# A change to a kernel

A Trainium2 kernel in raw Bass. Each change is traced through the code before it is run; then its result is given, and at the end why.

## The inputs

From the reference program:

~~~python
kernel_name = 'mk_flamingo_gated_d2_seqx_r8_112fb4'
~~~

The reference program's inputs, by name, type and shape:

~~~text
x: float32 [64, 64, 128]
ctx_1024: float32 [64, 64, 128]
g_xattn: float32 [2]
g_ffn: float32 [2]
L0_xattn_wq: float32 [128, 128]
L0_xattn_wk: float32 [128, 128]
L0_xattn_wv: float32 [128, 128]
L0_xattn_wo_w: float32 [128, 128]
L0_xattn_wo_b: float32 [128]
L0_ffn_gate_w: float32 [64, 128]
L0_ffn_gate_bias: float32 [64]
L0_ffn_Wg: float32 [64, 88, 128]
L0_ffn_Wu: float32 [64, 88, 128]
L0_ffn_Wd: float32 [64, 128, 88]
L0_ffn_Sg: float32 [176, 128]
L0_ffn_Su: float32 [176, 128]
L0_ffn_Sd: float32 [128, 176]
L1_xattn_W_q: float32 [128, 128]
L1_xattn_b_q: float32 [128]
L1_xattn_W_k: float32 [128, 128]
L1_xattn_b_k: float32 [128]
L1_xattn_W_v: float32 [128, 128]
L1_xattn_b_v: float32 [128]
L1_xattn_W_o: float32 [128, 128]
L1_xattn_b_o: float32 [128]
L1_ffn_Wg: float32 [128, 8]
L1_ffn_W1: float32 [8, 128, 512]
L1_ffn_b1: float32 [8, 512]
L1_ffn_W2: float32 [8, 512, 128]
L1_ffn_b2: float32 [8, 128]
~~~

## The kernel

This version passes the check below. Parts that the changes do not touch are left out, as marked.

~~~python
import numpy as np
from contextlib import ExitStack
import concourse.bass as bass
from concourse import mybir
ALU = mybir.AluOpType
ACT = mybir.ActivationFunctionType
AX = mybir.AxisListType
F32 = mybir.dt.float32
F32R = mybir.dt.float32r
BF16 = mybir.dt.bfloat16
I32 = mybir.dt.int32
U32 = mybir.dt.uint32
P = 128
BATCH, SEQ, D = 64, 64, 128
# ... lines 15 to 28 left out
TILES = TOK // P
TOPK0 = 8
HALVES = 2
# ... lines 32 to 34 left out
BLOCKS = TOK // HALVES * TOPK0 // P + E0
# ... lines 36 to 39 left out
NB = 4
SHB = TILES // 2
HRTB = BLOCKS // NB
RTB = HALVES * HRTB
NBT = SHB + RTB
XR = 3
YR = 2
PICK_AT = 4
SHIFT_AT = HRTB + 4
COMBINE_AT = HRTB + 8
# ... lines 50 to 117 left out
def build(nc, A, out):
    x_dram = A["x"].rearrange("b s d -> (b s) d").rearrange("(t p) d -> p t d", p=P)
    out_dram = out.rearrange("b s d -> (b s) d").rearrange("(t p) d -> p t d", p=P)
    with ExitStack() as ctx:
# ... lines 122 to 128 left out
        xs = nc.dram_tensor("expert_rows", (ROWS, D), I32).ap()
        flat = xs.rearrange("r d -> (r d)")
        ys = nc.dram_tensor("expert_results", (HALVES * BLOCKS * P, D), I32).ap()
        xs1 = nc.dram_tensor("expert_rows1", (ROWS1, D), I32).ap()
        flat1 = xs1.rearrange("r d -> (r d)")
        ys1 = nc.dram_tensor("expert_results1", (NBLOCKS1 * P, D), I32).ap()
# ... lines 135 to 153 left out
        xg1 = sb("xg1", [P, XR, NB, P])
        xgT1 = sb("xgT1", [P, 2, NB, P])
        yb1 = sb("yb1", [P, YR, NB, P])
        chosen = sb("chosen", [P, TILES, TOPK1, E1])
        picked = sb("picked", [P, HTILES, TOPK1, E1])
        filler = sb("filler", [P, (E0 + 2) * WROW - E1 * W1ROW - WRING * W1C - (XR + 2 + YR) * NB * P - TILES * TOPK1 * E1 * 3 // 2 - 4 * TOPK0 * P])
# ... lines 160 to 172 left out
        tabT = sb("tails", [1, HALVES * E0], I32)
# ... lines 174 to 187 left out
        tabs1 = sb("tabs1", [1, 2 * E1 + 2 * NBLOCKS1], I32)
# ... lines 189 to 209 left out
        with nc.sbuf_tensor("arena", [P, 6144], F32) as arena:
# ... lines 211 to 216 left out
            xg = arena[:, 0:1536].rearrange("p (u b d) -> p u b d", u=XR, b=NB)
# ... lines 218 to 221 left out
            yb = arena[:, 4992:6016].rearrange("p (u b d) -> p u b d", u=YR, b=NB)
# ... lines 223 to 227 left out
        tabs = sb("tabs", [P, 1024], I32)
# ... lines 229 to 254 left out
        s_load = [sem(f"rows_loaded{i}") for i in range(XR)]
        s_store = [sem(f"rows_stored{i}") for i in range(YR)]
        s_gath = [sem(f"rows_gathered{i}") for i in range(4)]
        b_xt, b_xtc, b_gu, b_act, b_h = sem("blk_xt"), sem("blk_xt_copied"), sem("blk_gate_up"), sem("blk_act"), sem("blk_hid")
        b_ht, b_htc, b_y, b_yc = sem("blk_ht"), sem("blk_ht_copied"), sem("blk_down"), sem("blk_y_copied")
# ... lines 260 to 266 left out
        l_y, l_yc, l_comb = sem("late_down"), sem("late_y_copied"), sem("late_combined")
        s_setup, s_half = sem("identities_made"), sem("half_made")
        def layer_semaphores(L):
            names = (
                "weights", "prep",
                "stats", "varp", "rstd", "neg", "xn", "xt", "xt_copied", "kp", "k_masked", "qp", "q_done", "vp", "v_masked",
                "scores", "max_done", "shifted", "probs", "pt", "pt_copied", "op", "rden", "o_done",
                "at", "at_copied", "y", "resid", "stats2", "varp2", "rstd2", "neg2", "xn2", "x2t", "x2t_copied",
                "lg", "lg_read", "sig", "route", "chain")
            names += (
                ("tanh", "k_read", "k_added", "q_read"),
                ("bias_row", "a2v"))[L]
            S = {name: sem(f"{name}{L}") for name in names}
            S["ctx"] = [sem(f"ctx_loaded{L}_{i}") for i in range(2)]
            if L == 1:
                S["k_read"], S["q_read"] = S["k_masked"], S["q_done"]
            return S
        layers = [layer_semaphores(0), layer_semaphores(1)]
        block = ctx.enter_context(nc.Block())
        def has_group(j):
            return [0 <= j - lag < GROUPS for lag in range(LAGS)]
        def registers(eng, table, at, n, top):
            _, values = nc.values_load_multi_w_load_instructions(
                table[:, at:at + n], engines=(eng.engine,), min_val=0, max_val=top,
                skip_runtime_bounds_check_because="the table holds clamped block numbers")
            return values
        def slots(step, steps):
            for j in range(steps):
                step(j, *has_group(j))
        @block.sync
        def _(sp):
            sp.dma_start(cst[:], A["cst"]).then_inc(s_const, 16)
            sp.dma_start(blk[:], A["sel0"]).then_inc(s_const, 16)
            sp.dma_start(blk1[:], A["sel1"]).then_inc(s_const, 16)
            def small(L, S):
                pre = f"L{L}_"
                if L == 0:
                    sp.dma_start(gates[:, 0:2], A["g_xattn"].rearrange("(a n) -> a n", a=1).to_broadcast([P, 2])).then_inc(S["weights"], 16)
                    sp.dma_start(gates[:, 2:4], A["g_ffn"].rearrange("(a n) -> a n", a=1).to_broadcast([P, 2])).then_inc(S["weights"], 16)
                for n, s in enumerate(("q", "k")):
                    src = A[pre + "w" + s]
                    sp.dma_start(wqk[:, n, 0:src.shape[1]], src).then_inc(S["weights"], 16)
                sp.dma_start(wv[:], A[pre + "wv"]).then_inc(S["weights"], 16)
                sp.dma_start(wo[:], A[pre + "wo"]).then_inc(S["weights"], 16)
                r = A[pre + "router"]
                sp.dma_start(wr[:, 0:r.shape[1]], r).then_inc(S["weights"], 16)
                sp.dma_start(brow[:, 0, :], A[pre + "bo"].rearrange("(a n) -> a n", a=1).to_broadcast([P, P])).then_inc(S["weights"], 16)
                if L == 0:
                    sp.dma_start(brow[:, 1, 0:E0], A["L0_ffn_gate_bias"].rearrange("(a n) -> a n", a=1).to_broadcast([P, E0])).then_inc(S["weights"], 16)
                else:
                    sp.dma_start(bcol[:, 2:3], A["L1_bv"].rearrange("(n a) -> n a", a=1)).then_inc(S["weights"], 16)
                    sp.dma_start(bcol[:, 0:1], A["L1_bq"].rearrange("(n a) -> n a", a=1)).then_inc(S["weights"], 16)
                    sp.dma_start(bcol[:, 1:2], A["L1_bk"].rearrange("(n a) -> n a", a=1)).then_inc(S["weights"], 16)
            def load_x(first_part, last_part):
                tiles = TOK // P // 4
                for t in range(first_part * tiles, last_part * tiles, tiles):
                    sp.dma_start(x[:, t * P:(t + tiles) * P].rearrange("p (t d) -> p t d", d=P),
                                 x_dram[:, t:t + tiles, :]).then_inc(s_x[t // tiles], 16)
            mixed = A["mix0"].rearrange("p (c w) -> p c w", w=CW[0])
            def load_piece(e, c, times, q, r, n):
                experts, chunks = slice(e, e + 16 * (times - 1) + 1, 16), slice(c, c + 11 * (times - 1) + 1, 11)
                for half in range(2):
                    sp.dma_start(wexp[:, experts, half * I0 + q:half * I0 + q + n], mixed[:, chunks, half * P + r:half * P + r + n]).then_inc(s_wexp, 16)
                sp.dma_start(wexp[q:q + n, experts, 2 * I0:WROW], mixed[r:r + n, chunks, 2 * P:3 * P]).then_inc(s_wexp, 16)
            def load_experts():
                starts = sorted(set(range(0, PERIOD, I0)) | set(range(0, PERIOD, P)))
                for n, (i, k) in enumerate(zip(starts, starts[1:] + [PERIOD])):
                    sp.wait_ge(layers[0]["vp"], n // 3 + 1)
                    load_piece(i // I0, i // P, 5 if k <= SHARED else 4, i % I0, i % P, k - i)
            def load_mixture():
                mixed1 = A["mix1"].rearrange("p (e c a n) -> p e c a n", e=E1, c=FC, a=2)
                for e in range(E1):
                    sp.wait_ge(layers[1]["vp"], e + 1)
                    for a, at in ((0, 0), (1, W2C)):
                        sp.dma_start(wx[:, e, at:at + F1].rearrange("p (c n) -> p c n", c=FC), mixed1[:, e, :, a, :]).then_inc(s_ffw, 16)
                sp.dma_start(wx[:, :, F1:F1 + FC], A["b1"].rearrange("p (e c) -> p e c", e=E1)).then_inc(s_ffw, 16)
                for e in range(E1):
                    sp.dma_start(wx[:, e, W2B:W1ROW], A["L1_ffn_b2"][e:e + 1, :].to_broadcast([P, P])).then_inc(s_ffw, 16)
            def zero_late_tails(h):
                sp.wait_ge(l_tab, (1, 4)[h])
# ... lines 347 to 352 stand in the diff
                rows[m] = registers(sp, tabR1, m * NB, NB, (ROWS1 - P) * D)
                for b in range(NB):
                    sp.dma_start(xg1[:, m % XR, b, :].bitcast(I32), flat1[bass.ds(rows[m][b], P * D)].rearrange("(p d) -> p d", d=D)).then_inc(s_load[m % XR], 16)
            def zero_tails(first_tail, n):
                for at in registers(sp, tabT, first_tail, n, (ROWS - DUMMIES * P - P) * D):
                    sp.dma_start(flat[bass.ds(at, P * D)].rearrange("(p d) -> p d", d=D), zero[:].bitcast(I32)).then_inc(s_tail[first_tail // E0], 16)
            rows = {}
            def load_rows(m):
                if m >= XR:
                    sp.wait_ge(b_xt, SHB + m - XR + 1)
                rows[m] = registers(sp, tabR, m * NB, NB, (ROWS - P) * D)
                for b in range(NB):
                    sp.dma_start(xg[:, m % XR, b, :].bitcast(I32), flat[bass.ds(rows[m][b], P * D)].rearrange("(p d) -> p d", d=D)).then_inc(s_load[m % XR], 16)
            load_x(0, 1)
            small(0, layers[0])
            load_x(1, 4)
            load_experts()
            sp.wait_ge(s_setup, 8)
            for h in range(HALVES):
                for i in range(DUMMIES):
                    at = h * HROWS + E0 * CAP + i * P
                    sp.dma_start(xs[at:at + P, :], zero[:].bitcast(I32)).then_inc(s_pad, 16)
                for i in range(E1):
                    at = h * HROWS1 + E1 * CAP + i * P
                    sp.dma_start(xs1[at:at + P, :], zero[:].bitcast(I32)).then_inc(s_pad, 16)
            for h in range(HALVES):
                sp.wait_ge(s_tab, h + 1)
                for e in range(0, E0, 4):
                    zero_tails(h * E0 + e, 4)
            sp.wait_ge(s_pad, HALVES * (DUMMIES + E1) * 16)
            sp.wait_ge(s_tail[0], E0 * 16)
            sp.wait_ge(s_scat[0], HTILES * TOPK0 * 16)
# ... lines 385 to 396 stand in the diff
                sp.wait_ge(l_tab, (3, 6)[h])
                sp.wait_ge(s_tail[h], (E0 + E1) * 16)
                sp.wait_ge(s_scat[h], HTILES * (TOPK0 + TOPK1) * 16)
                for m in range(h * BATCHES1, (h + 1) * BATCHES1):
                    load_late_rows(m)
            for t in range(0, TILES, FTILES):
                sp.wait_ge(l_comb, (t + FTILES) * TOPK1)
                sp.dma_start(out_dram[:, t:t + FTILES, :],
                             x[:, t * P:(t + FTILES) * P].rearrange("p (t d) -> p t d", d=P)).then_inc(s_out, 16)
            sp.wait_ge(s_out, TILES // FTILES * 16)
        N_SMALL = [9 * 16, 9 * 16]
        N_MIX = (2 * E1 + 1 + E1) * 16
        N_EXP = 26 * 3 * 16
        STORED = [[((h * HRTB - u + YR - 1) // YR) * 16 for u in range(YR)] for h in range(1, HALVES + 1)]
        STORED1 = [[STORED[1][u] + ((h * BATCHES1 - u + YR - 1) // YR) * 16 for u in range(YR)] for h in range(1, HALVES + 1)]
        @block.tensor
        def _(pe):
            ident = cst[:, C_ID:C_ID + P]
            def attention(L):
                S = layers[L]
                pe.wait_ge(s_setup, 8)
                pe.wait_ge(S["weights"], N_SMALL[L])
                if L:
                    pe.matmul(w2[0:1, 384:512], bcol[:, 2:3], wo[:], start=True, stop=True).then_inc(S["bias_row"], 1)
                    pe.wait_ge(S["prep"], 1)
                row = crow[0:1, :] if L else brow[0:1, 0, :]
                mask, totals, bases = ((masks, total, base), (masks1, total1, base1))[L]
                masked, summed, ranked, keyed = ((s_mask, s_cum, s_rank, s_key), (l_mask, l_cum, l_rank, l_slot))[L]
                def step(j, f, m, v, b, r, k):
                    F, M, V, B, R, K = j, j - 1, j - 2, j - 3, j - 4, j - 5
                    EL = (E0, E1)[L]
                    def scores():
                        pe.wait_ge(S["q_done"], M + 1)
                        pe.wait_ge(S["k_masked"], M + 1)
                        if M:
                            pe.wait_ge(S["probs"], M * 4)
                        for half in range(2):
                            for side in range(2):
                                for u in range(4):
                                    rows = slice(32 * u, 32 * u + 32)
                                    bb = half * 2 + side
                                    out = score[u][side * SEQ:(side + 1) * SEQ, half * 256:(half + 1) * 256]
                                    mm = pe.matmul(out, qT[rows, M % 2, bb * SEQ:(bb + 1) * SEQ], km[rows, M % 2, bb, :, :],
                                                   start=half == 0, stop=False, skip_group_check=True)
                                    if L and half and side:
                                        mm.then_inc(S["scores"], 1)
                        if L == 0:
                            for u in range(4):
                                pe.matmul(score[u][:, :], idb[:], band[:].unsqueeze(1).to_broadcast([P, 8, 64]),
                                          start=False, stop=False, skip_group_check=True).then_inc(S["scores"], 1)
                    def shift(u):
                        pe.wait_ge(S["max_done"], M * 4 + (u + 1))
                        pe.matmul(score[u][:, :], idr[:], nmax[:, u, :].unsqueeze(2).to_broadcast([P, 8, 64]),
                                  start=False, stop=True, skip_group_check=True).then_inc(S["shifted"], 1)
                    def turn(u):
                        pe.wait_ge(S["probs"], V * 4 + (u + 1))
                        w = (w0, w3, w3, w3)[u]
                        if u == 0:
                            pe.wait_ge(S["q_read"], min(j, GROUPS))
                        if u == 1 and r:
                            pe.wait_ge(S["lg_read"], R + 1)
                        for bb in range(GB):
                            mm = pe.transpose(w[:, bb * P:(bb + 1) * P], work[:, u, bb * P:(bb + 1) * P], ident)
                        mm.then_inc(S["pt"], 1)
                    def values(u):
                        pe.wait_ge(S["pt_copied"], V * 4 + (u + 1))
                        if u == 0:
                            pe.wait_ge(S["v_masked"], V + 1)
                        if u % 2 == 0 and V * 2 + u // 2:
                            pe.wait_ge(S["o_done"], V * 2 + u // 2)
                        for pair in range(4):
                            h = u * 4 + pair % 2 * 2
                            at = pair // 2 * 8 * VW + (u % 2 * 4 + pair % 2 * 2) * VW
                            for b2 in range(2):
                                mm = pe.matmul(w2[b2 * SEQ:(b2 + 1) * SEQ, at:at + 2 * VW],
                                               work2[:, u % 2, pair * P + b2 * SEQ:pair * P + (b2 + 1) * SEQ],
                                               vm[:, V % 3, pair // 2 * 2 + b2, h:h + 2, :], start=True, stop=True,
                                               skip_group_check=True)
                        mm.then_inc(S["op"], 1)
                    def turn_x():
# ... lines 477 to 597 left out
            def experts():
# ... lines 599 to 602 left out
                def turn_rows(n):
                    m = n - SHB
                    if m >= 0:
                        pe.wait_ge(s_load[m % XR], (m // XR + 1) * NB * 16)
                    if n > 1:
                        pe.wait_ge(b_xtc, n - 1)
                    for b in range(NB if m >= 0 else 2):
                        mm = pe.transpose(bank[n % 2][:, b * P:(b + 1) * P], xg[:, m % XR, b, :] if m >= 0 else xn2all[:, 2 * n + b, :], ident)
                    mm.then_inc(b_xt, 1)
                def gate_up(n):
                    m = n - SHB
# ... lines 614 to 634 left out
                def down(n):
                    m = n - SHB
                    pe.wait_ge(b_htc, n + 1)
                    if n:
                        pe.wait_ge(b_yc, n)
# ... lines 640 to 655 left out
            def late_experts():
# ... lines 657 to 660 left out
                def turn_rows(m):
                    pe.wait_ge(s_load[m % XR], (RTB // XR + m // XR + 1) * NB * 16)
                    if m > 1:
                        pe.wait_ge(l_xtc, m - 1)
                    for b in range(NB):
                        mm = pe.transpose(bank[m % 2][:, b * P:(b + 1) * P], xg1[:, m % XR, b, :], ident)
# ... lines 667 to 706 left out
        def _(act):
            def attention(L):
# ... lines 709 to 712 left out
                if L:
                    act.wait_ge(b_y, NBT)
                    for u in range(YR):
                        act.wait_ge(s_store[u], STORED[1][u])
# ... lines 717 to 750 left out
                    def copy_xn():
                        act.wait_ge(S["xt"], F + 1)
                        act.activation(xnT[:, F % 2, :], w0[:, 0:GTOK], ACT.Copy).then_inc(S["xt_copied"], 1)
                    def mask_keys():
                        if L == 0:
                            act.wait_ge(S["k_added"], F + 1)
                        else:
                            act.wait_ge(S["kp"], F + 1)
                            if F == 0:
                                act.wait_ge(S["prep"], 1)
                        for h in range(4):
                            if L == 0:
                                a = act.activation(km[:, F % 2, :, h, :], kr[:].rearrange("p (b s) -> p b s", s=SEQ), ACT.Copy,
                                                   scale=cst[:, C_HM + h:C_HM + h + 1])
                            else:
                                a = act.activation(km[:, F % 2, :, h, :], w0[:, 0:GTOK].rearrange("p (b s) -> p b s", s=SEQ), ACT.Identity,
                                                   bias=bk4[:, h:h + 1], scale=cst[:, C_HM + h:C_HM + h + 1])
                        a.then_inc(S["k_masked"], 1)
                    def norm2_apply():
                        act.wait_ge(S["neg2"], B + 1)
                        if L and B == 0:
                            act.wait_ge(s_comb, HTILES * TOPK0)
                        for t in range(2):
                            a = act.activation(xn2all[:, B * 2 + t, :],
                                               x[:, B * GTOK + t * P:B * GTOK + (t + 1) * P], ACT.Identity,
                                               bias=nm2[:, t:t + 1], scale=rs2[:, t:t + 1])
                        a.then_inc(S["xn2"], 1)
                    def copy_xn2():
                        if R:
                            act.wait_ge(S["lg"], R)
                        act.wait_ge(S["x2t"], R + 1)
                        act.activation(ysb[:, 0:GTOK], w3[:, 0:GTOK], ACT.Copy).then_inc(S["x2t_copied"], 1)
                    def read_logits():
                        if R:
                            act.wait_ge(S["route"] if L else S["sig"], (R - 1) * 4 + 1)
                        act.wait_ge(S["lg"], R + 1)
                        if L == 0:
                            act.activation(sg[:], w3[:, 2 * P:2 * P + 2 * E0], ACT.Exp, scale=-1.0).then_inc(S["lg_read"], 1)
                        else:
                            act.activation(sg[:, 0:2 * E1], w3[:, 2 * P:2 * P + 2 * E1], ACT.Copy).then_inc(S["lg_read"], 1)
                    def exp_logits():
                        act.wait_ge(S["sig"], R * 2 + 2)
                        act.activation(sc[:, 0:2 * E1], choice[:, 0:2 * E1], ACT.Exp).then_inc(S["a2v"], 1)
                    if f and 0 < j < GROUPS - 1:
                        act.wait_ge(S["kp"], j)
                        load_context(j + 1)
                    if v: copy_turned(0)
                    if r: copy_xn2()
                    if f: norm_apply()
                    if r: read_logits()
                    if f: mask_values()
                    if v: copy_turned(1)
                    if b: copy_attn()
                    if m: exps(0)
                    if r and L: exp_logits()
                    if f: copy_xn()
                    if v: copy_turned(2)
                    if m: exps(1)
                    if f and L: mask_keys()
                    if v: copy_turned(3)
                    if m: exps(2)
                    if f and L == 0: mask_keys()
                    if b: norm2_apply()
                    if m: exps(3)
                slots(step, STEPS)
            def experts():
                def copy_rows(n):
                    act.wait_ge(b_xt, n + 1)
                    if n > 1:
                        act.wait_ge(b_gu, 2 * (n - 1))
                    w = NB * P if n >= SHB else 2 * P
                    act.activation(xgT[:, n % 2, :, :].rearrange("p b n -> p (b n)")[:, 0:w], bank[n % 2][:, 0:w], ACT.Copy).then_inc(b_xtc, 1)
                def gate(n):
                    for h in range(2):
                        act.wait_ge(b_gu, 2 * n + h + 1)
                        act.activation(hs[:, n % 2, 2 * h:2 * h + 2, :],
                                       bank[2 + 2 * (n % 2) + h][:, 0:4 * I0].rearrange("p (b g i) -> p b g i", b=2, g=2)[:, :, 0, :],
                                       ACT.Silu).then_inc(b_act, 1)
                def keep_rows(m):
                    act.wait_ge(b_y, SHB + m + 1)
# ... lines 831 to 839 stand in the diff
                for n in range(NBT):
# ... lines 841 to 848 stand in the diff
                    if m > 1:
                        act.wait_ge(l_up, (m - 1) * NB)
                    act.activation(xgT1[:, m % 2, :, :].rearrange("p b n -> p (b n)"), bank[m % 2][:, :], ACT.Copy).then_inc(l_xtc, 1)
                def gelus(i):
                    act.wait_ge(l_up, i + 1)
                    if i >= WRING:
                        act.wait_ge(l_y, i - WRING + 1)
                    for c in range(FC):
                        a = act.activation(hT1[:, i % WRING, c, :], bank[2 + i % 3][:, c * P:(c + 1) * P], ACT.Gelu_apprx_tanh,
                                           bias=wcopy[:, i % WRING, F1 + c:F1 + c + 1])
                    a.then_inc(l_act, 1)
                def store_rows(m):
                    act.wait_ge(l_yc, m + 1)
                    act.dma_start(ys1[m * NB * P:(m + 1) * NB * P, :].rearrange("(b p) d -> p b d", p=P), yb1[:, m % YR, :, :].bitcast(I32)).then_inc(s_store[m % YR], 16)
                copy_rows(0)
                for i in range(NBLOCKS1):
                    gelus(i)
                    m = i // NB
                    if i % NB == 1 and m + 1 < RT1: copy_rows(m + 1)
                    if i % NB == 3 and m: store_rows(m - 1)
                store_rows(RT1 - 1)
            attention(0)
            experts()
            attention(1)
            late_experts()
        @block.vector
        def _(dve):
            dve.wait_ge(s_const, 48)
            dve.tensor_copy(idr[:], cst[:, C_ID:C_ID + P]).then_inc(s_setup, 1)
            dve.tensor_copy(idb[:], cst[:, C_ID:C_ID + P]).then_inc(s_setup, 1)
            dve.tensor_copy(band[:], cst[:, C_BAND:C_BAND + 64]).then_inc(s_setup, 1)
            dve.tensor_copy(lei[:], blk[:, B_LE:B_LE + P]).then_inc(s_setup, 1)
            dve.tensor_copy(base[:].rearrange("p h e -> p (h e)"), blk[:, B_BASE:B_ROW]).then_inc(s_setup, 1)
            dve.memset(ones[:], 1.0)
            dve.memset(one[:], 1.0)
            dve.memset(masks[:, 0, 2, :], 0.0).then_inc(s_setup, 1)
            dve.memset(masks1[:, 0, 2, :], 0.0)
            dve.tensor_copy(base1[:].rearrange("p h e -> p (h e)"), blk1[:, K_BASE:K_AT])
            dve.memset(zero[:], 0.0).then_inc(s_setup, 1)
            dve.memset(ones1[:], 1.0).then_inc(s_setup, 1)
            dve.tensor_copy(vm[:].rearrange("p a b h x -> p (a b h) x")[:, :, HD].rearrange("p (n t) -> p n t", t=2),
                            cst[:, C_JM:C_JM + 2].unsqueeze(1).to_broadcast([P, 3 * GB * HEADS // 2, 2]))
            def attention(L):
                S = layers[L]
                E = (E0, E1)[L]
                if L == 0:
                    dve.wait_ge(S["tanh"], 1)
                    dve.tensor_scalar(gscale[:], gates[:, 2:3], RSCALE, None, ALU.mult)
                else:
                    dve.wait_ge(S["weights"], N_SMALL[L])
                    dve.wait_ge(S["bias_row"], 1)
                    dve.tensor_tensor(crow[:], w2[0:1, 384:512], brow[0:1, 0, :], ALU.add)
                dve.tensor_scalar(bk4[:], cst[:, C_HM:C_HM + 4], bcol[:, 1:2] if L else 0.0, None, ALU.mult).then_inc(S["prep"], 1)
                def norm_stats(unit, first_tile, tiles):
                    if L:
                        dve.wait_ge(s_comb, (unit + 1) * 2 * TOPK0)
                    else:
                        dve.wait_ge(s_x[unit], 16)
                    for t in range(first_tile, first_tile + tiles):
                        a = dve.bn_stats(st[:, t, :], x[:, t * P:(t + 1) * P])
                    a.then_inc(S["stats"], 1)
                    dve.wait_ge(S["stats"], unit + 1)
                    for t in range(first_tile, first_tile + tiles):
                        a = dve.bn_aggr(mv[:, t, :], st[:, t, :])
                    a.then_inc(S["varp"], 1)
                def part_neg(part):
                    dve.wait_ge(S["rstd"], part * 2 + 2)
                    tiles = slice(part * 8, part * 8 + 8)
                    dve.scalar_tensor_tensor(nm[:, tiles], mv[:, tiles, 0], -1.0, rs[:, tiles], ALU.mult, ALU.mult).then_inc(S["neg"], 1)
                def step(j, f, m, v, b, r, k):
                    F, M, V, B, R, K = j, j - 1, j - 2, j - 3, j - 4, j - 5
                    def norm_neg():
                        dve.wait_ge(S["rstd"], F * 2 + 2)
                        dve.scalar_tensor_tensor(nm[:, F * 2:F * 2 + 2], mv[:, F * 2:F * 2 + 2, 0], -1.0, rs[:, F * 2:F * 2 + 2],
                                                 ALU.mult, ALU.mult).then_inc(S["neg"], 1)
                    def max_rows(u):
                        dve.wait_ge(S["scores"], M * 4 + (u + 1))
                        dve.tensor_reduce(nmax[:, u, :], score[u][:].rearrange("p (a k) -> p a k", k=SEQ), AX.X, ALU.max,
                                          negate=True).then_inc(S["max_done"], 1)
                    def outs(q):
# ... lines 929 to 1213 left out
            def experts():
# ... lines 1215 to 1227 left out
                def add_shared(n):
                    dve.wait_ge(b_y, n + 1)
                    xt = x[:, n * 2 * P:(n + 1) * 2 * P]
                    dve.scalar_tensor_tensor(xt, bank[7][:, 0:2 * P], gates[:, 2:3], xt, ALU.mult, ALU.add).then_inc(b_yc, 1)
# ... lines 1232 to 1271 left out
                for n in range(NBT):
                    copy_hidden(n)
                    if n + 1 < NBT: hidden(n + 1)
                    m = n - SHB
# ... lines 1276 to 1291 left out
                for t in range((RTB - 1 - COMBINE_AT) // 3 + 1, HTILES):
# ... lines 1293 to 1302 left out
            def late_experts():
# ... lines 1304 to 1315 left out
                def keep_rows(m):
                    dve.wait_ge(l_y, (m + 1) * NB)
                    if m >= YR:
                        dve.wait_ge(s_store[m % YR], STORED[1][m % YR] + m // YR * 16)
                    for b in range(NB):
                        a = dve.tensor_tensor(yb1[:, m % YR, b, :], bank[5 + m % 2][:, b * P:(b + 1) * P], wxflat[:, bass.ds(offsets[m][b] + W2B, P)], ALU.add)
# ... lines 1322 to 1368 left out
        def _(pool):
            def scatter(i):
# ... lines 1371 to 1373 left out
                pool.indirect_dma_start(xs, bass.IndirectOffsetOnAxis(ap=slot[:, t, k:k + 1], axis=0),
                                        xn2all[:, t, :].bitcast(I32), None).then_inc(s_scat[g // HGROUPS], 16)
            def gather(i):
# ... lines 1377 to 1381 left out
                if i % (HTILES * TOPK0) == 0:
                    pool.wait_ge(s_shift, 1 + 4 * (h + 1))
                    for u in range(YR):
                        pool.wait_ge(s_store[u], STORED[h][u])
                if k == 0 and t > 3:
                    pool.wait_ge(s_comb, (t - 3) * TOPK0)
                pool.indirect_dma_start(yg[h][:, t // 2 % 2, t % 2, k, :].bitcast(I32), None, ys,
# ... lines 1389 to 1394 left out
            def scatter_late(i):
# ... lines 1396 to 1398 left out
                pool.indirect_dma_start(xs1, bass.IndirectOffsetOnAxis(ap=slot1[:, t, k:k + 1], axis=0),
                                        xn2all[:, t, :].bitcast(I32), None).then_inc(s_scat[t // HTILES], 16)
            def gather_late(i):
# ... lines 1402 to 1405 left out
                if i % (HTILES * TOPK1) == 0:
                    pool.wait_ge(l_place, GROUPS + (h + 1) * 4)
                    for u in range(YR):
                        pool.wait_ge(s_store[u], STORED1[h][u])
                if k == 0 and t > 3:
                    pool.wait_ge(l_comb, (t - 3) * TOPK1)
                pool.indirect_dma_start(yg1[:, t % 4 * TOPK1 + k, :].bitcast(I32), None, ys1,
# ... lines 1413 to 1508 left out
~~~

## The check

Each version is built for the chip and then run in the instruction-level simulator with its race detector on. The run must end, and the outputs must be finite and agree with the reference within bounds. A version can fail by a data race, a semaphore race, a deadlock, NaN or inf, wrong values, a read of memory that it has not written, or a refusal by the build. The simulator fills memory that was never written with NaN and refuses most reads of bytes that still belong to an earlier tile.

## Change 1, to the kernel above

~~~diff
--- before.py
+++ after.py
@@ -347,6 +347,9 @@
                 for e in range(0, E1, 4):
                     for at in registers(sp, tabT1, h * E1 + e, 4, (ROWS1 - E1 * P - P) * D):
                         sp.dma_start(flat1[bass.ds(at, P * D)].rearrange("(p d) -> p d", d=D), zero[:].bitcast(I32)).then_inc(s_tail[h], 16)
+            def store_rows(m):
+                sp.wait_ge(b_yc, SHB + m + 1)
+                sp.dma_start(ys[m * NB * P:(m + 1) * NB * P, :].rearrange("(b p) d -> p b d", p=P), yb[:, m % YR, :, :].bitcast(I32)).then_inc(s_store[m % YR], 16)
             def load_late_rows(m):
                 if m >= XR:
                     sp.wait_ge(l_xt, m - XR + 1)
@@ -385,12 +388,17 @@
             sp.wait_ge(s_tab, 4)
             for m in range(RTB):
                 if m == HRTB:
+                    for late in range(HRTB - XR, HRTB):
+                        store_rows(late)
                     sp.wait_ge(s_tail[1], E0 * 16)
                     sp.wait_ge(s_scat[1], HTILES * TOPK0 * 16)
                 load_rows(m)
+                if m >= XR and not HRTB <= m < HRTB + XR: store_rows(m - XR)
                 if m == HRTB // 2:
                     sp.wait_ge(s_slot, GROUPS * 2)
                     small(1, layers[1])
+            for m in range(RTB - XR, RTB):
+                store_rows(m)
             load_mixture()
             for h in range(HALVES):
                 zero_late_tails(h)
@@ -831,9 +839,6 @@
                     if m >= YR:
                         act.wait_ge(s_store[m % YR], m // YR * 16)
                     act.activation(yb[:, m % YR, :, :].rearrange("p b d -> p (b d)"), bank[7][:, :], ACT.Copy).then_inc(b_yc, 1)
-                def store_rows(m):
-                    act.wait_ge(b_yc, SHB + m + 1)
-                    act.dma_start(ys[m * NB * P:(m + 1) * NB * P, :].rearrange("(b p) d -> p b d", p=P), yb[:, m % YR, :, :].bitcast(I32)).then_inc(s_store[m % YR], 16)
                 copy_rows(0)
                 gate(0)
                 copy_rows(1)
@@ -841,8 +846,6 @@
                     if n + 1 < NBT: gate(n + 1)
                     if n + 2 < NBT: copy_rows(n + 2)
                     if n >= SHB: keep_rows(n - SHB)
-                    if n > SHB: store_rows(n - SHB - 1)
-                store_rows(RTB - 1)
             def late_experts():
                 def copy_rows(m):
                     act.wait_ge(l_xt, m + 1)
~~~

### Trace

1. The diff, hunk by hunk.
   - Hunk 1 defines `store_rows(m)` in the SP block. It waits on `b_yc`, reads `yb[:, m % YR]`, writes DRAM `ys` and increments `s_store[m % YR]`.
   - Hunk 2 places the calls. At `m == HRTB`, stores HRTB-3 to HRTB-1 come before the second half's waits and loads. Other stores follow `load_rows(m)` with a lag of XR = 3, and three more come after the loop, before `load_mixture()`.
   - Hunk 3 removes the ACT definition of `store_rows`.
   - Hunk 4 removes the ACT calls with a lag of one, and the final one.

2. Is each batch stored exactly once? Trips m = 3 to HRTB-1 store 0 to HRTB-4. The boundary trip stores HRTB-3, HRTB-2 and HRTB-1. Trips HRTB to HRTB+2 are excluded by `not HRTB <= m < HRTB + XR`. Trips HRTB+3 to RTB-1 store HRTB to RTB-4, and the trailing loop stores the last three. Each number in 0..RTB-1 occurs once and in ascending order, so the totals in `STORED` still match.

3. Is the store legal on SP, and is its source complete? It is a plain DMA from SBUF to DRAM of one 4-byte dtype, bitcast to I32, with neither cast nor accumulate. The Trainium skill's DMA page places plain copies on SP or ACT alike. The source `yb[:, m % YR]` is written by `act.activation(yb[:, m % YR, :, :]..., ACT.Copy).then_inc(b_yc, 1)`, and the store waits `b_yc >= SHB + m + 1`. `add_shared` supplies the first SHB increments on DVE, and each `keep_rows` supplies one more. The wait for batch m is therefore met by ACT's copy of batch m.

4. Can two stores on one `s_store` semaphore confuse a wait? Batches 0 and 2 share slot 0. `keep_rows(2)` waits `s_store[0] >= 16`, and store 2 waits for `keep_rows(2)`. Store 0 has fully landed before store 2 is issued, so no partial counts mix. The same wait protects the overwrite of `yb` slot 0.

5. First trips on SP. m = 0, 1, 2 issue loads only. At m = 3, `load_rows(3)` waits `b_xt >= SHB + 1`, met when batch 0 is transposed. Then `store_rows(0)` waits `b_yc >= SHB + 1`. What does ACT need before `keep_rows(0)`? At n = SHB the printed order is `gate(n + 1)`, `copy_rows(n + 2)`, `keep_rows(n - SHB)`. `copy_rows(SHB + 2)` waits `b_xt >= SHB + 3`, which is the transpose of batch 2. Batch 2 is already loaded, so `load_rows(3)` is not even required.

6. Middle trip m inside the first half. `store_rows(m-3)` needs `keep_rows(m-3)`. That sits on ACT behind `copy_rows` of batch m-1, whose load preceded this trip. It also needs the store of batch m-5, issued at trip m-2. `load_rows(m)` needs only the transpose of batch m-3. A lag of three therefore leaves the two batches of lookahead that ACT's program order demands. The printed lines close no cycle here.

7. Boundary trip, m = HRTB. SP has issued loads 0 to HRTB-1 and stores 0 to HRTB-4. It now executes `for late in range(HRTB - XR, HRTB): store_rows(late)` before `load_rows(HRTB)`. Does each of the three have its lookahead loaded?
   - late = HRTB-3 waits `b_yc >= SHB + HRTB - 2`. ACT iteration n = SHB + HRTB - 3 runs `copy_rows(SHB + HRTB - 1)`, for batch HRTB-1. That batch is loaded, so this store can go.
   - late = HRTB-2 waits `b_yc >= SHB + HRTB - 1`. ACT iteration n = SHB + HRTB - 2 runs `gate(SHB + HRTB - 1)`, then `copy_rows(SHB + HRTB)`, and only then `keep_rows(HRTB - 2)`.

8. Following that `copy_rows(SHB + HRTB)`: its first line is `act.wait_ge(b_xt, n + 1)`, here `b_xt >= SHB + HRTB + 1`. The guard `if n + 2 < NBT` does not skip it, since NBT = SHB + 2*HRTB. The printed `b_xt` increment is one per PE `turn_rows(n)`. The increment needed comes from n = SHB + HRTB, m = HRTB. That call first waits `s_load[m % XR]` for `(HRTB // XR + 1) * NB * 16`, and each batch raises its slot by NB * 16 = 64. Batches 0..HRTB-1 with the same remainder number exactly HRTB // XR, so slot HRTB % XR holds 64 * (HRTB // XR). It is short by one whole batch.

9. Can any other DMA supply the missing 64? `s_load` is raised in `load_rows` and `load_late_rows`, both on SP and both later in SP's program order than the stalled `store_rows(HRTB - 2)`. The cycle closes. SP waits for `b_yc` from `keep_rows(HRTB-2)`. ACT is stopped before it in `copy_rows(SHB + HRTB)`, waiting for `b_xt`. PE waits for `s_load` of batch HRTB. That load sits behind SP's wait.

10. Could ACT or DVE get around it? ACT executes its stream in order, and the Trainium skill's TensorE page calls the ACT and DVE queues strict FIFO. `keep_rows` cannot overtake the waiting `copy_rows`. DVE's printed `b_yc` increment is in `add_shared(n)`, whose operand is the shared pair of tiles for n. The left-out tail of DVE's loop is not guessed at, but the routed increment is the one ACT makes in `keep_rows`.

11. Why the removed form had no such edge: ACT called `store_rows(n - SHB - 1)` after `keep_rows`, and SP at `m == HRTB` waited only for tails and scatters. Row loading never depended on results having been copied out. Now it does, with a lag of one or two at the boundary against a required lag of three.

12. Remaining places. In the trailing loop all loads are issued, and the guard `n + 2 < NBT` drops `copy_rows` in the last two iterations, so it would drain. `load_mixture()` would be delayed, but it comes after the boundary. `small(1, layers[1])` at m == HRTB // 2 keeps its `s_slot` wait. Pool's `gather` waits on `STORED[0]`, which also needs stores HRTB-2 and HRTB-1, so it would stall as another victim.

13. Weighing. Counts, operand legality and the `yb` and `s_store` ordering hold. The store of batch HRTB-2 at the half boundary closes a four-link wait cycle over SP, ACT and PE that does not depend on timing. No race was found in the printed accesses before that point. The forecast is a deadlock at the start of the second half's row loads.

Verdict before the run: it deadlocks (chance of passing: 3 in 100).

### Result

The version deadlocked.

~~~text
DeadlockException: Deadlock detected!
simulate(): machine quiescent with 8 timeline(s) still parked — deadlock:
  Core 0: ACT waits for PE, PE waits for SP, SP waits for ACT.
  Core 0: ACT is stuck at I-19869 (EventSemaphore, just before kernel.py:830): blk_xt (Sem118) is 64 and must be >= 65. PE I-9811 (Matmult, kernel.py:618) would add 1, but comes 4 instructions after I-9807, where PE is stuck; 47 more instructions would add to it.
  Core 0: PE is stuck at I-9807 (EventSemaphore, just before kernel.py:618): rows_loaded0 (Sem109) is 1024 and must be >= 1088. SP I-2168 (DMACopy, kernel.py:368) would add 16, but comes 5 instructions after I-2151, where SP is stuck; 91 more instructions would add to it.
  Core 0: SP is stuck at I-2151 (DMACopy, kernel.py:352): blk_y_copied (Sem126) is 62 and must be >= 63. ACT I-19873 (Activation, kernel.py:841) would add 1, but comes 3 instructions after I-19869, where ACT is stuck; 49 more instructions would add to it.
  Core 0: DVE is stuck at I-23952 (EventSemaphore, just before kernel.py:1230): blk_ht (Sem123) is 63 and must be >= 64. PE I-9847 (Matmult, kernel.py:641) would add 1, but comes 18 instructions after I-9807, where PE is stuck; 48 more instructions would add to it.
  Core 0: PL is stuck at I-28427 (TensorTensor, kernel.py:1396): weights_picked (Sem137) is 54 and must be >= 56. DVE I-23960 (TensorScalarPtr, kernel.py:1258) would add 1, but comes 5 instructions after I-23952, where DVE is stuck; 9 more instructions would add to 
~~~

## Trying a fix

Steps 7 to 9 found it: SP's `blk_y_copied` 62 against 63 is `store_rows(HRTB - 2)`, ACT's `blk_xt` 64 against 65, PE's `rows_loaded0` 1024 against 1088. With ACT's loop order kept, a repair must issue batch HRTB's load before that store; extending the lag-three schedule across the boundary does so.

~~~diff
--- before.py
+++ after.py
@@ -389,10 +389,8 @@
             for m in range(RTB):
                 if m == HRTB:
-                    for late in range(HRTB - XR, HRTB):
-                        store_rows(late)
                     sp.wait_ge(s_tail[1], E0 * 16)
                     sp.wait_ge(s_scat[1], HTILES * TOPK0 * 16)
                 load_rows(m)
-                if m >= XR and not HRTB <= m < HRTB + XR: store_rows(m - XR)
+                if m >= XR: store_rows(m - XR)
                 if m == HRTB // 2:
                     sp.wait_ge(s_slot, GROUPS * 2)
~~~

Every `store_rows(m - XR)` now follows the load of batch m, while ACT needs only batch m - 1 before that copy. Trips XR to RTB - 1 and the trailing loop still store each batch once, in order. The last three stores of the first half now follow the `s_scat[1]` wait; the last two already depended on batch HRTB's load in the passing version. Left-out Pool and DVE order is the remaining risk, and it is small. Chance of passing: 92 in 100.

The patched version passed the check.

The pass confirms that the lag-three schedule removes the cycle at the half boundary; the patched version was not run on a chip. The patch cures the fault. It gives up the flush before the second half: store HRTB - 3, which could go there, now also stands behind the waits on `s_tail[1]` and `s_scat[1]`. That is no new dependence against the passing version: there all three stores, not only the last two, stood behind the load of batch HRTB, because ACT issued store HRTB - 3 after `copy_rows(SHB + HRTB)` in the iteration n = SHB + HRTB - 2. The risk named for left-out Pool and DVE order did not show. The two edits, the removed flush and the widened guard, were tested only together.

## Why change 1 failed

The rule comes from ACT's printed loop: `copy_rows(n + 2)` precedes `keep_rows(n - SHB)`, so SP may wait for store m only when the loads up to m + 2, as far as they exist, are already issued. Before the change the stores stood on ACT, and no wait for `b_yc` stood in front of SP's loads.

A chip would hang too: no schedule meets these waits, and the Trainium skill's page on debugging hangs names unsatisfiable semaphore waits as a cause.

The trace in hindsight. The forecast was right, and steps 7 to 9 decided it. Step 11 is false in "Row loading never depended on results having been copied out". `load_rows(m)` waits for the transpose of batch m - 3, that transpose waits on `b_xtc`, and the ACT `copy_rows` behind it follows `keep_rows` of batch m - 8. The old form had an edge, but one that reached far enough back to be harmless. Step 11 also miscounts the lag: stores HRTB - 3, HRTB - 2 and HRTB - 1 had two, one and no later batches loaded, and two are enough, as step 7 shows for the first of them. Step 13's "four-link wait cycle" miscounts: the message shows three waits, one each on SP, ACT and PE, joined by program order. Step 12's stalled `gather` is not shown by the message: Pool is parked on `weights_picked`, behind DVE. Its claim that the trailing loop drains is borne out by the pass of the patched version, which keeps that loop.

To carry over. When stores move onto the in-order queue that also issues loads, compute for each store, above all at a flush in mid-loop, the highest load its producer's program order needs first, and check that this load is already issued.
